# Second-pass schedule: node work of the last block, spacing of the y splits in the opening, and the place of the output epilogue on the vector engine

A Trainium2 kernel in raw Bass, reviewed for correctness before it was run.

## The reference

~~~python
import numpy as np
import jax
import jax.numpy as jnp
def _softmax(x, axis=-1):
    return jax.nn.softmax(x, axis=axis)
def _gelu(x):
    return jax.nn.gelu(x, approximate=True)
def _silu(x):
    return jax.nn.silu(x)
def _sigmoid(x):
    return jax.nn.sigmoid(x)
def _layernorm(x, axis=-1, eps=1e-05):
    m = jnp.mean(x, axis=axis, keepdims=True)
    v = jnp.var(x, axis=axis, keepdims=True)
    return (x - m) / jnp.sqrt(v + eps)
def _scatter_add(tgt, idx, src, axis=0):
    return tgt.at[idx].add(src)
def _segment_sum(src, seg, n):
    return jax.ops.segment_sum(src, seg, n)
kernel_name = 'mk_adj_preln_d2_adj_r2_fa40a3'
def setup_inputs(seed: int=0):
    np.random.seed(seed)
    _w = jnp.asarray
    def _rec_inputs():
        import jax
        import jax.numpy as jnp
        _gk = jax.random.key(seed)
        x = -0.0005207 + 1.001 * jax.random.normal(jax.random.fold_in(_gk, 1), (4096, 128), jnp.float32)
        _a = jax.random.bernoulli(jax.random.fold_in(_gk, 2), 0.000488281, (4096, 4096))
        _a = jnp.logical_or(_a, jnp.eye(4096, dtype=bool))
        _af = _a.astype(jnp.float32)
        _af = _af * jax.random.uniform(jax.random.fold_in(_gk, 3), (4096, 4096), jnp.float32, 0.05, 1)
        adj = _af
        return (x, adj)
    x, adj = _rec_inputs()
    def _L0_gnn_setup():
        import jax, jax.numpy as jnp
        import numpy as np
        N = 4096
        D = 128
        L = 3
        def _cxin_conv(x, a, eps, W, b):
            ax = a @ x
            h = ax + (1.0 + eps[0]) * ax
            for i in range(L):
                h = jax.nn.relu(h @ W[i].T + b[i])
            return h
        key = jax.random.key(seed)
        ks = jax.random.split(key, 8)
        s = 1.0 / np.sqrt(D)
        return {'x1': jax.random.normal(ks[0], (N, D), jnp.float32), 'x2': jax.random.normal(ks[1], (N, D), jnp.float32), 'G1': jax.random.uniform(ks[2], (N, N), jnp.float32), 'G2': jax.random.uniform(ks[3], (N, N), jnp.float32), 'eps1': jnp.zeros((1,), jnp.float32), 'eps2': jnp.zeros((1,), jnp.float32), 'W1': jax.random.normal(ks[4], (L, D, D), jnp.float32) * s, 'b1': jnp.zeros((L, D), jnp.float32), 'W2': jax.random.normal(ks[5], (L, D, D), jnp.float32) * s, 'b2': jnp.zeros((L, D), jnp.float32), 'Wm': jax.random.normal(ks[6], (D, 2 * D), jnp.float32) * (1.0 / np.sqrt(2 * D)), 'bm': jnp.zeros((D,), jnp.float32)}
    _L0_gnn_all = _L0_gnn_setup()
    _L0_gnn_in = {k: v for k, v in _L0_gnn_all.items() if k in ('x2', 'eps1', 'eps2', 'W1', 'b1', 'W2', 'b2', 'Wm', 'bm')}
    del _L0_gnn_all
    def _L1_gnn_setup():
        import jax, jax.numpy as jnp
        import numpy as np
        N = 10000
        D = 128
        F = 128
        K = F // 8
        key = jax.random.key(seed)
        k1, k2, k3, k4, k5 = jax.random.split(key, 5)
        h = jax.random.normal(k1, (N, D), dtype=jnp.float32)
        adj = jax.random.uniform(k2, (N, N), dtype=jnp.float32)
        W1 = jax.random.normal(k3, (D, K), dtype=jnp.float32) * 0.05
        W2 = jax.random.normal(k4, (K, D, F), dtype=jnp.float32) * 0.05
        b = jax.random.normal(k5, (K, F), dtype=jnp.float32) * 0.05
        return {'h': h, 'adj': adj, 'W1': W1, 'W2': W2, 'b': b}
    _L1_gnn_all = _L1_gnn_setup()
    _L1_gnn_in = {k: v for k, v in _L1_gnn_all.items() if k in ('W1', 'W2', 'b')}
    del _L1_gnn_all
    return {'x': x, 'adj': adj, 'L0_gnn_x2': _L0_gnn_in['x2'], 'L0_gnn_eps1': _L0_gnn_in['eps1'], 'L0_gnn_eps2': _L0_gnn_in['eps2'], 'L0_gnn_W1': _L0_gnn_in['W1'], 'L0_gnn_b1': _L0_gnn_in['b1'], 'L0_gnn_W2': _L0_gnn_in['W2'], 'L0_gnn_b2': _L0_gnn_in['b2'], 'L0_gnn_Wm': _L0_gnn_in['Wm'], 'L0_gnn_bm': _L0_gnn_in['bm'], 'L1_gnn_W1': _L1_gnn_in['W1'], 'L1_gnn_W2': _L1_gnn_in['W2'], 'L1_gnn_b': _L1_gnn_in['b']}
def reference(x, adj, L0_gnn_x2, L0_gnn_eps1, L0_gnn_eps2, L0_gnn_W1, L0_gnn_b1, L0_gnn_W2, L0_gnn_b2, L0_gnn_Wm, L0_gnn_bm, L1_gnn_W1, L1_gnn_W2, L1_gnn_b):
    import jax
    import jax.numpy as jnp
    def _L0_gnn_ref(x1, x2, G1, G2, eps1, eps2, W1, b1, W2, b2, Wm, bm):
        import jax, jax.numpy as jnp
        import numpy as np
        N = 4096
        D = 128
        L = 3
        def _cxin_conv(x, a, eps, W, b):
            ax = a @ x
            h = ax + (1.0 + eps[0]) * ax
            for i in range(L):
                h = jax.nn.relu(h @ W[i].T + b[i])
            return h
        out1 = _cxin_conv(x1, G1, eps1, W1, b1)
        out2 = _cxin_conv(x2, G2, eps2, W2, b2)
        merged = jnp.concatenate((out1, out2), axis=1)
        return merged @ Wm.T + bm
    def _L1_gnn_ref(h, adj, W1, W2, b):
        import jax, jax.numpy as jnp
        import numpy as np
        N = 10000
        D = 128
        F = 128
        K = F // 8
        node = h @ W1
        hw = jnp.einsum('nc,kcf->nkf', h, W2)
        x = jnp.einsum('nk,nkf->nf', node, hw)
        x = adj @ x
        x = x + node @ b
        return jax.nn.relu(x)
    h = jnp.maximum(_layernorm(x, axis=-1), 0.0)
    x = x + _L0_gnn_ref(h, L0_gnn_x2, adj, adj, L0_gnn_eps1, L0_gnn_eps2, L0_gnn_W1, L0_gnn_b1, L0_gnn_W2, L0_gnn_b2, L0_gnn_Wm, L0_gnn_bm)
    h = jnp.maximum(_layernorm(x, axis=-1), 0.0)
    x = x + _L1_gnn_ref(h, adj, L1_gnn_W1, L1_gnn_W2, L1_gnn_b)
    return x
_drawn_inputs = setup_inputs
def setup_inputs(seed=0):
    import zlib
    import numpy as np
    out = dict(_drawn_inputs(seed))
    spreads = {'L0_gnn_b1': (0.0, 0.1), 'L0_gnn_b2': (0.0, 0.1), 'L0_gnn_bm': (0.0, 0.1)}
    factors = {}
    for name, (base, spread) in spreads.items():
        noise = np.random.default_rng([zlib.crc32(name.encode()), seed]).standard_normal(out[name].shape)
        drawn = base * np.exp(spread * noise) if base else spread * noise
        out[name] = jnp.asarray(drawn.astype(out[name].dtype))
    for name, factor in factors.items():
        out[name] = (out[name] * factor).astype(out[name].dtype)
    return out
~~~

## The kernel before

This version passed the check below.

~~~python
from contextlib import ExitStack
import concourse.bass as bass
from concourse import mybir
F32 = mybir.dt.float32
F32R = mybir.dt.float32r
ALU = mybir.AluOpType
ACT = mybir.ActivationFunctionType
P = 128
D = 128
BLOCK = 512
TILES = BLOCK // P
PER_CHUNK = 2
RAW_RING = 8
RING = 4
LAG = 3
LAYERS = 3
BRANCHES = 2
LN_EPS = 1e-5
LN_STEPS = 9
FIRST_PASS = {"mlp": (1, 2, 3), "merge": 5, "turn": 8, "aux": 10, "pair": lambda n: 11 + n // 4}
SECOND_PASS = {"mlp": (3, 5, 8), "merge": 11, "turn": 15, "aux": 17, "pair": lambda n: 18 + n // 3}
def plan(steps):
    by_chunk = {}
    for chunk, step in steps:
        by_chunk.setdefault(chunk, []).append(step)
    return by_chunk
def two_layer_graph_kernel(nc, x, adj_t, x2, square_w, small_w, basis_w, row_w, pair_w, out):
    N = x.shape[0]
    NODE_TILES = N // P
    BLOCKS = N // BLOCK
    CHUNKS = NODE_TILES // PER_CHUNK
    K = basis_w.shape[0]
    QK = BLOCK // D
    QUARTERS = K // QK
    BANKS = TILES * QUARTERS
    AUX = D + K
    PAIRS = BLOCKS // 2
    MERGE = BRANCHES * LAYERS * D
    SUM_STEPS = QUARTERS + 1
    LATE = CHUNKS - BLOCK // P // PER_CHUNK
    opening = ([(0, c) for c in range(LATE)] + [(1, c) for c in range(LATE)]
               + [(0, c) for c in range(LATE, CHUNKS)] + [(1, c) for c in range(LATE, CHUNKS)])
    END_OF_0 = opening.index((0, CHUNKS - 1))
    x_tiles = x.rearrange("(t p) d -> p t d", p=P)
    x2_tiles = x2.rearrange("(t p) d -> p t d", p=P)
    out_tiles = out.rearrange("(b t p) d -> b p t d", p=P, t=TILES)
    x0_dram = nc.dram_tensor("x0_kept", (P, NODE_TILES, D), F32, kind="Internal").ap()
    node_b_dram = nc.dram_tensor("node_b_kept", (P, NODE_TILES, D), F32, kind="Internal").ap()
    BATCHES = (range(0, 1), range(1, 4), range(4, BLOCKS))
    BATCH_OF = [n for n, groups in enumerate(BATCHES) for _ in groups]
    def batch_tiles(n):
        return slice(BATCHES[n][0] * TILES, (BATCHES[n][-1] + 1) * TILES)
    def tiles_of(g):
        return slice(g * TILES, (g + 1) * TILES)
    with ExitStack() as ctx:
        def sb(name, shape, dt=F32, within=ctx):
            return within.enter_context(nc.sbuf_tensor(name, shape, dt))
        def sem(name):
            return ctx.enter_context(nc.semaphore(name))
        adj_raw = sb("adj_raw", [P, RAW_RING, PER_CHUNK * BLOCK])
        adj_hi = sb("adj_hi", [P, RING, PER_CHUNK * BLOCK], F32R)
        adj_lo = sb("adj_lo", [P, RING, PER_CHUNK * BLOCK], F32R)
        h_hi = sb("h_hi", [P, NODE_TILES, D], F32R)
        h_lo = sb("h_lo", [P, NODE_TILES, D], F32R)
        y_hi, y_lo = h_hi, h_lo
        y = sb("y", [P, NODE_TILES, D])
        pair_hi = sb("pair_hi", [P, K * D], F32R)
        pair_lo = sb("pair_lo", [P, K * D], F32R)
        aux_hi = sb("aux_hi", [P, AUX], F32R)
        aux_lo = sb("aux_lo", [P, AUX], F32R)
        square_hi = sb("square_hi", [P, MERGE + BRANCHES * D], F32R)
        square_lo = sb("square_lo", [P, MERGE + BRANCHES * D], F32R)
        small = sb("small", [P, K + BRANCHES * LAYERS])
        basis = sb("basis", [K, D + P])
        rows = sb("rows", [P, D + BRANCHES])
        ident = sb("ident", [P, P])
        ln_eps = sb("ln_eps", [P, 1])
        act_f32 = sb("act_f32", [P, BRANCHES, BLOCK])
        act_hi = sb("act_hi", [P, BRANCHES, BLOCK], F32R)
        act_lo = sb("act_lo", [P, BRANCHES, BLOCK], F32R)
        x0_new = sb("x0_new", [P, TILES, D])
        normed = sb("normed", [P, TILES, D])
        node_b_new = sb("node_b_new", [P, TILES, D])
        h2t_hi = sb("h2t_hi", [P, BLOCK], F32R)
        h2t_lo = sb("h2t_lo", [P, BLOCK], F32R)
        node = sb("node", [P, TILES, K])
        prod = sb("prod", [P, QUARTERS, QK, D])
        psums = sb("psums", [P, QK, D])
        halves = sb("halves", [P, NODE_TILES, 6])
        stat = sb("stat", [P, 8, NODE_TILES])
        var, std, rstd, newton, mean, mean_gap, squares, spare = (stat[:, n, :] for n in range(8))
        with ExitStack() as first_pass:
            x2_hi = sb("x2_hi", [P, NODE_TILES, D], F32R, first_pass)
            x2_lo = sb("x2_lo", [P, NODE_TILES, D], F32R, first_pass)
        x0 = sb("x0", [P, NODE_TILES, D])
        node_b = sb("node_b", [P, NODE_TILES, D])
        biased_y = node_b_new
        out_buf = [x0_new, normed]
        x2_raw = prod[:].rearrange("p q k f -> p q (k f)")
        bank = [ctx.enter_context(nc.psum_tensor(f"bank{n}", [P, BLOCK], F32)) for n in range(8)]
        acc_h, acc_x2 = bank[0], bank[1]
        acc_y = [bank[0], bank[1]]
        mlp_acc = [bank[2], bank[3]]
        pair_acc = bank[4:8]
        merged, turned = bank[4], bank[5]
        out_acc = [bank[6], bank[7]]
        raw_full = [sem(f"raw_full{n}") for n in range(RAW_RING)]
        hi_ready = sem("hi_ready")
        lo_ready = sem("lo_ready")
        chunk_used = sem("chunk_used")
        x_in = [sem(f"x_in{g}") for g in range(BLOCKS)]
        x2_in = [sem(f"x2_in{n}") for n in range(QUARTERS)]
        square_in = sem("square_in")
        small_in = sem("small_in")
        basis_in = sem("basis_in")
        rows_in = sem("rows_in")
        pair_in = sem("pair_in")
        consts = sem("consts")
        ln_step = sem("ln_step")
        ln_root = sem("ln_root")
        normed_ready = sem("normed_ready")
        h_hi_ready = sem("h_hi_ready")
        h_lo_ready = sem("h_lo_ready")
        bm_added = sem("bm_added")
        x2_hi_ready = sem("x2_hi_ready")
        x2_lo_ready = sem("x2_lo_ready")
        scale_ready = sem("scale_ready")
        w1b_done = sem("w1b_done")
        square_hi_ready = sem("square_hi_ready")
        square_lo_ready = sem("square_lo_ready")
        aux_hi_ready = sem("aux_hi_ready")
        aux_lo_ready = sem("aux_lo_ready")
        pair_hi_ready = sem("pair_hi_ready")
        pair_lo_ready = sem("pair_lo_ready")
        acc_h_done = sem("acc_h_done")
        act_f32_ready = [sem(f"act{n}_f32_ready") for n in range(BRANCHES)]
        act_hi_ready = [sem(f"act{n}_hi_ready") for n in range(BRANCHES)]
        act_lo_ready = [sem(f"act{n}_lo_ready") for n in range(BRANCHES)]
        mlp_done = [sem(f"mlp{n}_done") for n in range(BRANCHES)]
        merge_done = sem("merge_done")
        x0_ready = sem("x0_ready")
        x0_stored = sem("x0_stored")
        turn_done = sem("turn_done")
        h2t_hi_ready = sem("h2t_hi_ready")
        h2t_lo_ready = sem("h2t_lo_ready")
        aux_done = sem("aux_done")
        node_ready = sem("node_ready")
        node_b_stored = sem("node_b_stored")
        pair_done = sem("pair_done")
        prod_done = sem("prod_done")
        sum_step = sem("sum_step")
        y_hi_ready = sem("y_hi_ready")
        y_lo_ready = sem("y_lo_ready")
        kept_in = [sem("kept_in0"), sem("kept_in1")]
        accy_out = sem("accy_out")
        back_done = sem("back_done")
        biased = sem("biased")
        out_ready = sem("out_ready")
        out_stored = [sem(f"out_stored{n}") for n in range(2)]
        block = ctx.enter_context(nc.Block())
        @block.sync
        def _(sp):
            def load_chunk(sequence, source, c):
                slot = c % RAW_RING
                sp.dma_start(adj_raw[:, slot, :], adj_t[source, c]).then_inc(raw_full[slot], 16)
            def slot_free(blk, c):
                sp.wait_ge(lo_ready, blk * CHUNKS + c - RAW_RING + 1)
            def load_x(g):
                sp.dma_start(y[:, tiles_of(g), :], x_tiles[:, tiles_of(g), :]).then_inc(x_in[g], 16)
            def load_x2(g):
                if g >= QUARTERS:
                    sp.wait_ge(x2_lo_ready, g - QUARTERS + 1)
                slot = g % QUARTERS
                sp.dma_start(x2_raw[:, slot, :].rearrange("p (t d) -> p t d", t=TILES),
                             x2_tiles[:, tiles_of(g), :]).then_inc(x2_in[slot], 16)
            for g in range(BLOCKS):
                load_x(g)
                if g < QUARTERS:
                    load_x2(g)
                if g == 0:
                    load_chunk(0, 0, 0)
                    load_chunk(0, 0, 1)
                if g == 1:
                    load_chunk(0, 0, 2)
                    load_chunk(0, 0, 3)
            for c in range(RING, CHUNKS):
                if c >= RAW_RING:
                    slot_free(0, c)
                load_chunk(0, 0, c)
                if c >= RAW_RING and c - RAW_RING + QUARTERS < BLOCKS:
                    load_x2(c - RAW_RING + QUARTERS)
            sp.wait_ge(x2_lo_ready, BLOCKS)
            sp.dma_start(prod[:].rearrange("p q k f -> p (q k f)"), pair_w).then_inc(pair_in, 16)
            with sp.Fori(0, BLOCKS - 1) as b:
                for c in range(CHUNKS):
                    slot_free(b + 1, c)
                    load_chunk(b + 1, b + 1, c)
            def load_kept(part, tiles):
                sp.dma_start(x0[:, tiles, :], x0_dram[:, tiles, :]).then_inc(kept_in[part], 16)
                sp.dma_start(node_b[:, tiles, :], node_b_dram[:, tiles, :]).then_inc(kept_in[part], 16)
            LAST = BLOCKS - 1
            for at, (b, c) in enumerate(opening):
                slot_free(BLOCKS, at)
                sp.dma_start(adj_raw[:, at % RAW_RING, :], adj_t[b, c]).then_inc(raw_full[at % RAW_RING], 16)
                if at == RAW_RING + RING:
                    sp.wait_ge(chunk_used, BLOCKS * CHUNKS)
                    sp.wait_ge(x0_stored, 16 * LAST)
                    sp.wait_ge(node_b_stored, 16 * LAST)
                    load_kept(0, slice(0, LAST * TILES))
                if at == 2 * CHUNKS - 4:
                    sp.wait_ge(x0_stored, 16 * BLOCKS)
                    sp.wait_ge(node_b_stored, 16 * BLOCKS)
                    load_kept(1, tiles_of(LAST))
            def store(b, parity):
                sp.wait_ge(out_ready, b + 2)
                sp.dma_start(out_tiles[b], out_buf[parity][:]).then_inc(out_stored[parity], 16)
            def second_pass_block(b, parity):
                for c in range(CHUNKS):
                    slot_free(b + BLOCKS, c)
                    load_chunk(b + BLOCKS, b, c)
                    if c == CHUNKS - 4:
                        store(b - 2, parity)
            with sp.Fori(0, PAIRS - 1) as pair:
                second_pass_block(pair * 2 + 2, 0)
                second_pass_block(pair * 2 + 3, 1)
            store(BLOCKS - 2, 0)
            store(BLOCKS - 1, 1)
            for parity in range(2):
                sp.wait_ge(out_stored[parity], 16 * (PAIRS + 1))
        @block.gpsimd
        def _(pool):
            nc.gpsimd.memset(ln_eps[:], LN_EPS).then_inc(consts, 1)
            nc.gpsimd.memset(ident[:], 0.0).then_inc(consts, 1)
            pool.wait_ge(consts, 2)
            nc.gpsimd.affine_select(out=ident[:], in_=ident[:], compare_op=ALU.not_equal, fill=1.0, base=0,
                                    pattern=[[-1, P]], channel_multiplier=1).then_inc(consts, 1)
            def add_bm(g):
                pool.wait_ge(normed_ready, g + 1)
                bm = rows[:, 0:D].rearrange("p (o d) -> p o d", o=1).to_broadcast([P, TILES, D])
                nc.gpsimd.tensor_tensor(y[:, tiles_of(g), :], y[:, tiles_of(g), :], bm, ALU.add).then_inc(bm_added, 1)
            for g in range(BLOCKS):
                pool.wait_ge(x2_hi_ready, g + 1)
                slot = x2_raw[:, g % QUARTERS, :].rearrange("p (t d) -> p t d", t=TILES)
                nc.gpsimd.tensor_tensor(x2_lo[:, tiles_of(g), :], slot, x2_hi[:, tiles_of(g), :].bitcast(F32),
                                        ALU.subtract).then_inc(x2_lo_ready, 1)
                if g == 0:
                    pool.dma_start(act_f32[:].rearrange("p b n -> p (b n)"), square_w).then_inc(square_in, 16)
                    pool.dma_start(small[:], small_w).then_inc(small_in, 16)
                    pool.dma_start(basis[:], basis_w).then_inc(basis_in, 16)
                    pool.dma_start(rows[:], row_w.rearrange("(o e) -> o e", o=1).to_broadcast([P, D + BRANCHES])
                                   ).then_inc(rows_in, 16)
                if g == 2:
                    pool.wait_ge(rows_in, 16)
                if g >= 2:
                    add_bm(g - 2)
            add_bm(BLOCKS - 2)
            add_bm(BLOCKS - 1)
            for n in range(QUARTERS):
                cols = slice(n * BLOCK, (n + 1) * BLOCK)
                pool.wait_ge(pair_hi_ready, n + 1)
                nc.gpsimd.tensor_tensor(pair_lo[:, cols], prod[:, n, :, :].rearrange("p k f -> p (k f)"),
                                        pair_hi[:, cols].bitcast(F32), ALU.subtract).then_inc(pair_lo_ready, 1)
            nc.gpsimd.memset(psums[:, 0, 0:1], 0.0).then_inc(sum_step, SUM_STEPS)
            def keep(b):
                pool.wait_ge(x0_ready, b + 1)
                pool.wait_ge(node_ready, b * 2 + 2)
                t = bass.ds(b * TILES, TILES)
                pool.dma_start(x0_dram[:, t, :], x0_new[:]).then_inc(x0_stored, 16)
                pool.dma_start(node_b_dram[:, t, :], node_b_new[:]).then_inc(node_b_stored, 16)
            def sum_tile(b, j):
                banks = b * BANKS + j * QUARTERS + 1
                steps = (b * TILES + (j + 1)) * SUM_STEPS
                pool.wait_ge(prod_done, banks + 2)
                pool.wait_ge(sum_step, steps)
                nc.gpsimd.tensor_tensor(psums[:], prod[:, 0], prod[:, 1], ALU.add).then_inc(sum_step, 1)
                for q in range(2, QUARTERS):
                    pool.wait_ge(prod_done, banks + q + 1)
                    pool.wait_ge(sum_step, steps + q - 1)
                    nc.gpsimd.tensor_tensor(psums[:], psums[:], prod[:, q], ALU.add).then_inc(sum_step, 1)
                pool.wait_ge(sum_step, steps + QUARTERS - 1)
                nc.gpsimd.tensor_tensor(psums[:, 0:2], psums[:, 0:2], psums[:, 2:4], ALU.add).then_inc(sum_step, 1)
                pool.wait_ge(sum_step, steps + QUARTERS)
                nc.gpsimd.tensor_tensor(y[:, bass.ds(b * TILES + j, 1), :], psums[:, 0:1], psums[:, 1:2],
                                        ALU.add).then_inc(sum_step, 1)
            with pool.Fori(0, BLOCKS) as b:
                keep(b)
                for j in range(TILES):
                    if j == TILES - 1:
                        pool.wait_ge(x0_stored, b * 16 + 16)
                        pool.wait_ge(node_b_stored, b * 16 + 16)
                    sum_tile(b, j)
        @block.scalar
        def _(sc):
            def adj_hi_part(blk, c, held=True):
                rounds = CHUNKS // RAW_RING
                sc.wait_ge(raw_full[c % RAW_RING], (blk * rounds + c // RAW_RING + 1) * 16)
                if held:
                    sc.wait_ge(chunk_used, blk * CHUNKS + c - RING + 1)
                nc.scalar.activation(adj_hi[:, c % RING, :], adj_raw[:, c % RAW_RING, :], ACT.Copy).then_inc(hi_ready, 1)
            def root(n, tiles=slice(0, TILES)):
                sc.wait_ge(ln_step, n * LN_STEPS + 5)
                nc.scalar.activation(std[:, tiles], var[:, tiles], ACT.Sqrt).then_inc(ln_root, 1)
            def take_act(source, br, func, **affine):
                nc.scalar.activation(act_f32[:, br, :], source, func, **affine).then_inc(act_f32_ready[br], 1)
                nc.scalar.activation(act_hi[:, br, :], source, func, **affine).then_inc(act_hi_ready[br], 1)
            def take_acc(b, br):
                if br == 0:
                    sc.wait_ge(acc_h_done, b + 1)
                else:
                    sc.wait_ge(chunk_used, (b + 1) * CHUNKS)
                take_act((acc_h, acc_x2)[br][:], br, ACT.Copy, scale=rows[:, D + br:D + br + 1])
            def mlp_relu(b, layer):
                for br in range(BRANCHES):
                    sc.wait_ge(mlp_done[br], b * LAYERS + layer + 1)
                    at = K + br * LAYERS + layer
                    take_act(mlp_acc[br][:], br, ACT.Relu, bias=small[:, at:at + 1])
            def take_turned(b):
                sc.wait_ge(turn_done, b + 1)
                nc.scalar.activation(h2t_hi[:], turned[:], ACT.Relu).then_inc(h2t_hi_ready, 1)
            def take_aux(b):
                sc.wait_ge(sum_step, (b * TILES + 1) * SUM_STEPS)
                for half in range(2):
                    got = mlp_acc[half][:, 0:2 * AUX].rearrange("p (t c) -> p t c", t=2)
                    t = slice(2 * half, 2 * half + 2)
                    sc.wait_ge(aux_done, b * 2 + half + 1)
                    nc.scalar.activation(node_b_new[:, t, :], got[:, :, 0:D], ACT.Copy)
                    nc.scalar.activation(node[:, t, :], got[:, :, D:AUX], ACT.Copy).then_inc(node_ready, 1)
            def node_work(b, at):
                return plan([(LAG - 1, lambda: take_acc(b, 0)), (LAG - 1, lambda: take_acc(b, 1))]
                            + [(LAG + at["mlp"][n], lambda n=n: mlp_relu(b, n)) for n in range(LAYERS)]
                            + [(LAG + at["merge"], lambda: root(b + len(BATCHES))),
                               (LAG + at["turn"], lambda: take_turned(b)),
                               (LAG + at["aux"], lambda: take_aux(b))])
            sc.wait_ge(consts, 3)
            nc.scalar.activation(spare[:, 0:1], ln_eps[:], ACT.Sqrt)
            def x2_hi_part(g):
                sc.wait_ge(x2_in[g % QUARTERS], (g // QUARTERS + 1) * 16)
                nc.scalar.activation(x2_hi[:, tiles_of(g), :],
                                     x2_raw[:, g % QUARTERS, :].rearrange("p (t d) -> p t d", t=TILES),
                                     ACT.Copy).then_inc(x2_hi_ready, 1)
            def h_hi_part(g):
                sc.wait_ge(normed_ready, g + 1)
                nc.scalar.activation(h_hi[:, tiles_of(g), :], normed[:], ACT.Relu).then_inc(h_hi_ready, 1)
            x2_hi_part(0)
            root(0, batch_tiles(0))
            for c in range(CHUNKS):
                g = c // 2
                adj_hi_part(0, c, held=c >= RING)
                if c == 0:
                    h_hi_part(0)
                if c == 1:
                    root(1, batch_tiles(1))
                if c == 5:
                    root(2, batch_tiles(2))
                if g + 1 < BLOCKS:
                    if c % 2 == 0:
                        x2_hi_part(g + 1)
                    else:
                        h_hi_part(g + 1)
                if c == 8:
                    sc.wait_ge(square_in, 16)
                    nc.scalar.activation(square_hi[:], act_f32[:].rearrange("p b n -> p (b n)"),
                                         ACT.Copy).then_inc(square_hi_ready, 1)
                if c == 10:
                    sc.wait_ge(small_in, 16)
                    nc.scalar.activation(aux_hi[:, D:AUX], small[:, 0:K], ACT.Copy).then_inc(aux_hi_ready, 1)
                    sc.wait_ge(w1b_done, 1)
                    nc.scalar.activation(aux_hi[:, 0:D], bank[2][:, 0:D], ACT.Copy).then_inc(aux_hi_ready, 1)
            sc.wait_ge(scale_ready, 1)
            sc.wait_ge(square_lo_ready, 1)
            def pair_hi_part():
                sc.wait_ge(pair_in, 16)
                for n in range(QUARTERS):
                    nc.scalar.activation(pair_hi[:, n * BLOCK:(n + 1) * BLOCK],
                                         prod[:, n, :, :].rearrange("p k f -> p (k f)"),
                                         ACT.Copy).then_inc(pair_hi_ready, 1)
            pair_hi_part()
            with sc.Fori(0, BLOCKS - 1) as b:
                work = node_work(b, FIRST_PASS)
                for c in range(CHUNKS):
                    adj_hi_part(b + 1, c)
                    for step in work.get(c, []):
                        step()
            def y_hi_part(g):
                sc.wait_ge(sum_step, (g * TILES + TILES + 1) * SUM_STEPS)
                sc.wait_ge(chunk_used, (BLOCKS - 1) * CHUNKS + (g + 1) * TILES // PER_CHUNK)
                nc.scalar.activation(y_hi[:, tiles_of(g), :], y[:, tiles_of(g), :], ACT.Copy).then_inc(y_hi_ready, 1)
            def take_accy(b, parity, chunks):
                sc.wait_ge(chunk_used, chunks)
                nc.scalar.activation(act_f32[:, parity, :], acc_y[parity][:], ACT.Copy).then_inc(accy_out, 1)
            work = node_work(BLOCKS - 1, SECOND_PASS)
            for at in range(2 * CHUNKS):
                adj_hi_part(BLOCKS, at)
                if at < BLOCKS - 1:
                    y_hi_part(at)
                for step in work.get(at, []):
                    step()
                if at == LATE + LATE - 1:
                    y_hi_part(BLOCKS - 1)
                if at == 2 * CHUNKS - 1:
                    take_accy(0, 0, BLOCKS * CHUNKS + END_OF_0 + 1)
            def second_pass_block(b, parity):
                for c in range(CHUNKS):
                    adj_hi_part(b + BLOCKS, c)
                    if c == LAG - 1:
                        take_accy(b - 1, 1 - parity, (b + BLOCKS) * CHUNKS)
            with sc.Fori(0, PAIRS - 1) as pair:
                second_pass_block(pair * 2 + 2, 0)
                second_pass_block(pair * 2 + 3, 1)
            take_accy(BLOCKS - 1, 1, 2 * BLOCKS * CHUNKS)
        @block.vector
        def _(ve):
            def adj_lo_part(blk, c, held=True):
                ve.wait_ge(hi_ready, blk * CHUNKS + c + 1)
                if held:
                    ve.wait_ge(chunk_used, blk * CHUNKS + c - RING + 1)
                nc.vector.tensor_tensor(adj_lo[:, c % RING, :], adj_raw[:, c % RAW_RING, :],
                                        adj_hi[:, c % RING, :].bitcast(F32), ALU.subtract).then_inc(lo_ready, 1)
            def row_stats(n, rows, tiles):
                at = n * LN_STEPS
                for j in range(tiles.start, tiles.stop):
                    done = nc.vector.bn_stats(halves[:, j, :], rows[:, j, :])
                done.then_inc(ln_step, 1)
                ve.wait_ge(ln_step, at + 1)
                halves_t = halves[:, tiles, :]
                nc.vector.tensor_tensor(mean[:, tiles], halves_t[:, :, 1], halves_t[:, :, 4], ALU.add)
                nc.vector.tensor_tensor(mean_gap[:, tiles], halves_t[:, :, 1], halves_t[:, :, 4], ALU.subtract)
                nc.vector.tensor_tensor(squares[:, tiles], halves_t[:, :, 2], halves_t[:, :, 5],
                                        ALU.add).then_inc(ln_step, 1)
                ve.wait_ge(ln_step, at + 2)
                nc.vector.tensor_scalar(mean[:, tiles], mean[:, tiles], 0.5, None, ALU.mult)
                nc.vector.scalar_tensor_tensor(mean_gap[:, tiles], mean_gap[:, tiles], 0.25, mean_gap[:, tiles],
                                               ALU.mult, ALU.mult).then_inc(ln_step, 1)
                ve.wait_ge(ln_step, at + 3)
                nc.vector.scalar_tensor_tensor(squares[:, tiles], squares[:, tiles], 1.0 / D, mean_gap[:, tiles],
                                               ALU.mult, ALU.add).then_inc(ln_step, 1)
                ve.wait_ge(ln_step, at + 4)
                nc.vector.tensor_scalar(var[:, tiles], squares[:, tiles], LN_EPS, None, ALU.add).then_inc(ln_step, 1)
            def row_scale(n, tiles):
                at = n * LN_STEPS + 5
                r, t = rstd[:, tiles], newton[:, tiles]
                ve.wait_ge(ln_root, n + 1)
                nc.vector.reciprocal(r, std[:, tiles]).then_inc(ln_step, 1)
                ve.wait_ge(ln_step, at + 1)
                nc.vector.tensor_tensor(t, r, r, ALU.mult).then_inc(ln_step, 1)
                ve.wait_ge(ln_step, at + 2)
                nc.vector.scalar_tensor_tensor(t, t, -0.5, var[:, tiles], ALU.mult, ALU.mult).then_inc(ln_step, 1)
                ve.wait_ge(ln_step, at + 3)
                nc.vector.scalar_tensor_tensor(r, t, 1.5, r, ALU.add, ALU.mult).then_inc(ln_step, 1)
                ve.wait_ge(ln_step, at + 4)
            def normalize(rows, tiles):
                for j in range(TILES):
                    col = slice(tiles.start + j, tiles.start + j + 1)
                    done = nc.vector.tensor_scalar(normed[:, j, :], rows[:, tiles.start + j, :], mean[:, col],
                                                   rstd[:, col], ALU.subtract, ALU.mult)
                done.then_inc(normed_ready, 1)
            def act_lo_part(b, n):
                for br in range(BRANCHES):
                    ve.wait_ge(act_f32_ready[br], b * (LAYERS + 1) + n + 1)
                    ve.wait_ge(act_hi_ready[br], b * (LAYERS + 1) + n + 1)
                    nc.vector.tensor_tensor(act_lo[:, br, :], act_f32[:, br, :], act_hi[:, br, :].bitcast(F32),
                                            ALU.subtract).then_inc(act_lo_ready[br], 1)
            def add_residual(b):
                ve.wait_ge(merge_done, b + 1)
                ve.wait_ge(sum_step, (b * TILES + 1) * SUM_STEPS)
                nc.vector.tensor_tensor(x0_new[:], merged[:].rearrange("p (t d) -> p t d", t=TILES),
                                        y[:, bass.ds(b * TILES, TILES), :], ALU.add).then_inc(x0_ready, 1)
                ve.wait_ge(x0_ready, b + 1)
                row_stats(b + len(BATCHES), x0_new[:], slice(0, TILES))
            def scale_x0(b):
                row_scale(b + len(BATCHES), slice(0, TILES))
                normalize(x0_new[:], slice(0, TILES))
            def h2t_lo_part(b):
                ve.wait_ge(h2t_hi_ready, b + 1)
                nc.vector.scalar_tensor_tensor(h2t_lo[:], turned[:], 0.0, h2t_hi[:].bitcast(F32), ALU.max,
                                               ALU.subtract).then_inc(h2t_lo_ready, 1)
            def weigh(b, n):
                j, q = n // QUARTERS, n % QUARTERS
                ve.wait_ge(pair_done, b * BANKS + n + 1)
                ve.wait_ge(node_ready, b * 2 + j // 2 + 1)
                ve.wait_ge(sum_step, (b * TILES + j) * SUM_STEPS + max(q, 1))
                coef = node[:, j, q * QK:(q + 1) * QK].rearrange("p (k o) -> p k o", o=1).to_broadcast([P, QK, D])
                nc.vector.tensor_tensor(prod[:, q], pair_acc[q][:].rearrange("p (k f) -> p k f", k=QK), coef,
                                        ALU.mult).then_inc(prod_done, 1)
            def node_work(b, at, end):
                return plan([(LAG, lambda: act_lo_part(b, 0))]
                            + [(LAG + at["mlp"][n], lambda n=n: act_lo_part(b, n + 1)) for n in range(LAYERS)]
                            + [(LAG + at["merge"], lambda: add_residual(b)),
                               (LAG + at["merge"] + 1, lambda: scale_x0(b)),
                               (LAG + at["turn"], lambda: h2t_lo_part(b))]
                            + [(min(LAG + at["pair"](n), end), lambda n=n: weigh(b, n)) for n in range(BANKS)])
            nc.vector.memset(spare[:, 1:2], 0.0).then_inc(prod_done, 1)
            nc.vector.memset(spare[:, 2:3], 0.0).then_inc(out_ready, 1)
            for parity in range(2):
                nc.vector.memset(spare[:, 3 + parity:4 + parity], 0.0).then_inc(out_stored[parity], 16)
            def x_stats(n):
                for g in BATCHES[n]:
                    ve.wait_ge(x_in[g], 16)
                row_stats(n, y[:], batch_tiles(n))
            def h_lo_part(g):
                ve.wait_ge(h_hi_ready, g + 1)
                nc.vector.scalar_tensor_tensor(h_lo[:, tiles_of(g), :], normed[:], 0.0,
                                               h_hi[:, tiles_of(g), :].bitcast(F32), ALU.max,
                                               ALU.subtract).then_inc(h_lo_ready, 1)
            x_stats(0)
            row_scale(0, batch_tiles(0))
            normalize(y[:], tiles_of(0))
            for c in range(CHUNKS):
                g = c // 2
                adj_lo_part(0, c, held=c >= RING)
                if c == 0:
                    h_lo_part(0)
                    x_stats(1)
                if c == 1:
                    row_scale(1, batch_tiles(1))
                if c == 4:
                    x_stats(2)
                if c == 5:
                    row_scale(2, batch_tiles(2))
                if c % 2 == 0 and g > 0:
                    h_lo_part(g)
                if c % 2 == 1 and g + 1 < BLOCKS:
                    ve.wait_ge(h_lo_ready, g + 1)
                    normalize(y[:], tiles_of(g + 1))
            ve.wait_ge(rows_in, 16)
            nc.vector.tensor_scalar(rows[:, D:D + BRANCHES], rows[:, D:D + BRANCHES], 2.0, None,
                                    ALU.add).then_inc(scale_ready, 1)
            ve.wait_ge(square_hi_ready, 1)
            nc.vector.tensor_tensor(square_lo[:], act_f32[:].rearrange("p b n -> p (b n)"),
                                    square_hi[:].bitcast(F32), ALU.subtract).then_inc(square_lo_ready, 1)
            ve.wait_ge(aux_hi_ready, 2)
            nc.vector.tensor_tensor(aux_lo[:, D:AUX], small[:, 0:K], aux_hi[:, D:AUX].bitcast(F32), ALU.subtract)
            nc.vector.tensor_tensor(aux_lo[:, 0:D], bank[2][:, 0:D], aux_hi[:, 0:D].bitcast(F32),
                                    ALU.subtract).then_inc(aux_lo_ready, 1)
            ve.wait_ge(bm_added, BLOCKS)
            with ve.Fori(0, BLOCKS - 1) as b:
                work = node_work(b, FIRST_PASS, CHUNKS - 1)
                for c in range(CHUNKS):
                    adj_lo_part(b + 1, c)
                    for step in work.get(c, []):
                        step()
            def y_lo_part(g):
                ve.wait_ge(y_hi_ready, g + 1)
                nc.vector.tensor_tensor(y_lo[:, tiles_of(g), :], y[:, tiles_of(g), :],
                                        y_hi[:, tiles_of(g), :].bitcast(F32), ALU.subtract).then_inc(y_lo_ready, 1)
            def finish(b, parity):
                t = bass.ds(b * TILES, TILES)
                ve.wait_ge(back_done, b + 1)
                nc.vector.tensor_tensor(biased_y[:], out_acc[parity][:].rearrange("p (t d) -> p t d", t=TILES),
                                        node_b[:, t, :], ALU.add).then_inc(biased, 1)
                ve.wait_ge(biased, b + 1)
                ve.wait_ge(out_stored[parity], (b - parity) * 8 + 16)
                nc.vector.scalar_tensor_tensor(out_buf[parity][:], biased_y[:], 0.0, x0[:, t, :], ALU.max,
                                               ALU.add).then_inc(out_ready, 1)
            work = node_work(BLOCKS - 1, SECOND_PASS, 2 * CHUNKS - 1)
            for at in range(2 * CHUNKS):
                adj_lo_part(BLOCKS, at)
                if at < BLOCKS - 1:
                    y_lo_part(at)
                for step in work.get(at, []):
                    step()
                if at == LATE + LATE - 1:
                    y_lo_part(BLOCKS - 1)
            for part in range(2):
                ve.wait_ge(kept_in[part], 32)
            finish(0, 0)
            def second_pass_block(b, parity):
                for c in range(CHUNKS):
                    adj_lo_part(b + BLOCKS, c)
                    if c == LAG + 2:
                        finish(b - 1, 1 - parity)
            with ve.Fori(0, PAIRS - 1) as pair:
                second_pass_block(pair * 2 + 2, 0)
                second_pass_block(pair * 2 + 3, 1)
            finish(BLOCKS - 1, 1)
        @block.tensor
        def _(pe):
            def exact(acc, hi, lo, right_hi, right_lo, start, stop):
                nc.tensor.matmul(acc, hi, right_hi, start=start, stop=False)
                nc.tensor.matmul(acc, hi, right_lo, start=False, stop=False)
                return nc.tensor.matmul(acc, lo, right_hi, start=False, stop=stop)
            def times_adj(acc, hi, lo, c, slot):
                for n in range(PER_CHUNK):
                    k = c * PER_CHUNK + n
                    cols = slice(n * BLOCK, (n + 1) * BLOCK)
                    done = exact(acc[:], hi[:, k, :], lo[:, k, :], adj_hi[:, slot, cols], adj_lo[:, slot, cols],
                                 start=(k == 0), stop=(k == NODE_TILES - 1))
                return done
            def first_pass_chunk(blk, c, before=None):
                pe.wait_ge(lo_ready, blk * CHUNKS + c + 1)
                if c == 0 and before is not None:
                    pe.wait_ge(act_hi_ready[0], before * (LAYERS + 1) + 1)
                done = times_adj(acc_h, h_hi, h_lo, c, c % RING)
                if c == CHUNKS - 1:
                    done.then_inc(acc_h_done, 1)
                if c == 0 and before is not None:
                    pe.wait_ge(act_hi_ready[1], before * (LAYERS + 1) + 1)
                times_adj(acc_x2, x2_hi, x2_lo, c, c % RING).then_inc(chunk_used, 1)
            def first_chunk_of_all():
                pe.wait_ge(lo_ready, 1)
                pe.wait_ge(x2_lo_ready, 1)
                times_adj(acc_x2, x2_hi, x2_lo, 0, 0)
                pe.wait_ge(h_lo_ready, 1)
                times_adj(acc_h, h_hi, h_lo, 0, 0).then_inc(chunk_used, 1)
            def mlp_layer(b, layer):
                for br in range(BRANCHES):
                    w = slice((br * LAYERS + layer) * D, (br * LAYERS + layer + 1) * D)
                    pe.wait_ge(act_lo_ready[br], b * (LAYERS + 1) + layer + 1)
                    exact(mlp_acc[br][:], square_hi[:, w], square_lo[:, w], act_hi[:, br, :], act_lo[:, br, :],
                          start=True, stop=True).then_inc(mlp_done[br], 1)
            def merge(b):
                for br in range(BRANCHES):
                    pe.wait_ge(act_lo_ready[br], (b + 1) * (LAYERS + 1))
                pe.wait_ge(prod_done, b * BANKS + 1)
                for j in range(TILES):
                    cols = slice(j * P, (j + 1) * P)
                    for br in range(BRANCHES):
                        w = slice(MERGE + br * D, MERGE + (br + 1) * D)
                        done = exact(merged[:, cols], act_hi[:, br, cols], act_lo[:, br, cols], square_hi[:, w],
                                     square_lo[:, w], start=(br == 0), stop=(br == BRANCHES - 1))
                done.then_inc(merge_done, 1)
            def turn(b):
                pe.wait_ge(normed_ready, b + BLOCKS + 1)
                for j in range(TILES):
                    done = nc.tensor.transpose(turned[:, j * P:(j + 1) * P], normed[:, j, :], ident[:])
                done.then_inc(turn_done, 1)
            def aux(b):
                pe.wait_ge(h2t_lo_ready, b + 1)
                for j in range(TILES):
                    at = (j % 2) * AUX
                    cols = slice(j * P, (j + 1) * P)
                    done = exact(mlp_acc[j // 2][:, at:at + AUX], h2t_hi[:, cols], h2t_lo[:, cols], aux_hi[:],
                                 aux_lo[:], start=True, stop=True)
                    if j % 2 == 1:
                        done.then_inc(aux_done, 1)
            def pair_bank(b, n):
                j, q = n // QUARTERS, n % QUARTERS
                cols, part = slice(j * P, (j + 1) * P), slice(q * BLOCK, (q + 1) * BLOCK)
                if n >= QUARTERS:
                    pe.wait_ge(prod_done, b * BANKS + n - QUARTERS + 2)
                exact(pair_acc[q][:], h2t_hi[:, cols], h2t_lo[:, cols], pair_hi[:, part], pair_lo[:, part],
                      start=True, stop=True).then_inc(pair_done, 1)
            def node_work(b, at):
                return plan([(at["mlp"][n], lambda n=n: mlp_layer(b, n)) for n in range(LAYERS)]
                            + [(at["merge"], lambda: merge(b)),
                               (at["turn"], lambda: turn(b)),
                               (at["aux"], lambda: aux(b))]
                            + [(at["pair"](n), lambda n=n: pair_bank(b, n)) for n in range(BANKS)])
            first_chunk_of_all()
            for c in range(1, CHUNKS):
                if c % 2 == 0:
                    pe.wait_ge(h_lo_ready, c // 2 + 1)
                    pe.wait_ge(x2_lo_ready, c // 2 + 1)
                first_pass_chunk(0, c)
                if c == 4:
                    pe.wait_ge(basis_in, 16)
                    nc.tensor.matmul(bank[2][:, 0:D], basis[:, D:D + P], basis[:, 0:D], start=True,
                                     stop=True).then_inc(w1b_done, 1)
            pe.wait_ge(square_lo_ready, 1)
            pe.wait_ge(aux_lo_ready, 1)
            with pe.Fori(0, BLOCKS - 1) as b:
                work = node_work(b, FIRST_PASS)
                for c in range(CHUNKS):
                    first_pass_chunk(b + 1, c, before=b)
                    if c == FIRST_PASS["pair"](0):
                        pe.wait_ge(pair_lo_ready, QUARTERS)
                    for step in work.get(c, []):
                        step()
            def second_pass_chunk(parity, c, at, used):
                pe.wait_ge(lo_ready, used + 1)
                times_adj(acc_y[parity], y_hi, y_lo, c, at % RING).then_inc(chunk_used, 1)
            def turn_back(b, parity):
                pe.wait_ge(accy_out, b + 1)
                pe.wait_ge(out_ready, b - parity + 1)
                for j in range(TILES):
                    cols = slice(j * P, (j + 1) * P)
                    done = nc.tensor.transpose(out_acc[parity][:, cols], act_f32[:, parity, cols], ident[:])
                done.then_inc(back_done, 1)
            work = node_work(BLOCKS - 1, SECOND_PASS)
            for at, (b, c) in enumerate(opening):
                if c % 2 == 0:
                    pe.wait_ge(y_lo_ready, c // 2 + 1)
                if c == 0:
                    pe.wait_ge(act_hi_ready[b], (BLOCKS - 1) * (LAYERS + 1) + 1)
                second_pass_chunk(b, c, at, BLOCKS * CHUNKS + at)
                for step in work.get(at, []):
                    step()
            turn_back(0, 0)
            def second_pass_block(b, parity):
                for c in range(CHUNKS):
                    second_pass_chunk(parity, c, c, (b + BLOCKS) * CHUNKS + c)
                    if c == 1:
                        turn_back(b - 1, 1 - parity)
            with pe.Fori(0, PAIRS - 1) as pair:
                second_pass_block(pair * 2 + 2, 0)
                second_pass_block(pair * 2 + 3, 1)
            turn_back(BLOCKS - 1, 1)
def kernel(**inputs):
    import numpy as np
    import concourse.bacc as bacc
    from concourse.bass_utils import run_bass_kernel_spmd
    def plain(a):
        return np.ascontiguousarray(a)
    adj = np.asarray(inputs["adj"])
    n = adj.shape[0]
    blocks, chunks = n // BLOCK, n // (P * PER_CHUNK)
    adj_t = adj.reshape(blocks, BLOCK, chunks, PER_CHUNK, P).transpose(0, 2, 4, 3, 1)
    w1, w2 = np.asarray(inputs["L0_gnn_W1"]), np.asarray(inputs["L0_gnn_W2"])
    wm = np.asarray(inputs["L0_gnn_Wm"])
    node_w = np.asarray(inputs["L1_gnn_W1"])
    arrays = {
        "x": plain(inputs["x"]),
        "adj_t": plain(adj_t).reshape(blocks, chunks, P, PER_CHUNK * BLOCK),
        "x2": plain(inputs["L0_gnn_x2"]),
        "square_w": plain(np.concatenate([w1.transpose(2, 0, 1).reshape(D, -1), w2.transpose(2, 0, 1).reshape(D, -1),
                                          wm[:, :D].T, wm[:, D:].T], axis=1)),
        "small_w": plain(np.concatenate([node_w, np.asarray(inputs["L0_gnn_b1"]).T,
                                         np.asarray(inputs["L0_gnn_b2"]).T], axis=1)),
        "basis_w": plain(np.concatenate([np.asarray(inputs["L1_gnn_b"]), node_w.T], axis=1)),
        "row_w": plain(np.concatenate([np.asarray(inputs["L0_gnn_bm"]), np.asarray(inputs["L0_gnn_eps1"]),
                                       np.asarray(inputs["L0_gnn_eps2"])])),
        "pair_w": plain(np.asarray(inputs["L1_gnn_W2"]).transpose(1, 0, 2)).reshape(D, -1),
    }
    nc = bacc.Bacc("TRN2", target_bir_lowering=False, num_devices=1)
    args = [nc.dram_tensor(name, a.shape, mybir.dt.from_np(a.dtype), kind="ExternalInput").ap()
            for name, a in arrays.items()]
    out = nc.dram_tensor("out", (n, D), F32, kind="ExternalOutput").ap()
    two_layer_graph_kernel(nc, *args, out)
    result = run_bass_kernel_spmd(nc, [arrays], core_ids=[0])
    return result.results[0]["out"]
~~~

## The change

The change smooths the start and the steady state of the second adjacency pass. The last block's node work moves one chunk earlier. The hi/lo splits of `y` are issued every second chunk, just before TensorE needs them, instead of one per chunk at the start. The epilogue `finish` runs one block later, at chunk 1 of block b+2, so VectorE does not wait for a fresh transpose. A wait on `out_ready` keeps consecutive epilogues apart on their shared scratch.

~~~diff
--- before.py
+++ after.py
@@ -17,9 +17,9 @@
 BRANCHES = 2
 LN_EPS = 1e-5
 LN_STEPS = 9
 FIRST_PASS = {"mlp": (1, 2, 3), "merge": 5, "turn": 8, "aux": 10, "pair": lambda n: 11 + n // 4}
-SECOND_PASS = {"mlp": (3, 5, 8), "merge": 11, "turn": 15, "aux": 17, "pair": lambda n: 18 + n // 3}
+SECOND_PASS = {"mlp": (2, 4, 7), "merge": 10, "turn": 14, "aux": 16, "pair": lambda n: 17 + n // 3}
 def plan(steps):
     by_chunk = {}
     for chunk, step in steps:
         by_chunk.setdefault(chunk, []).append(step)
@@ -40,8 +40,9 @@
     LATE = CHUNKS - BLOCK // P // PER_CHUNK
     opening = ([(0, c) for c in range(LATE)] + [(1, c) for c in range(LATE)]
                + [(0, c) for c in range(LATE, CHUNKS)] + [(1, c) for c in range(LATE, CHUNKS)])
     END_OF_0 = opening.index((0, CHUNKS - 1))
+    y_parts_at = [0, 1] + [2 * g - 1 for g in range(2, BLOCKS - 1)] + [2 * LATE - 1]
     x_tiles = x.rearrange("(t p) d -> p t d", p=P)
     x2_tiles = x2.rearrange("(t p) d -> p t d", p=P)
     out_tiles = out.rearrange("(b t p) d -> b p t d", p=P, t=TILES)
     x0_dram = nc.dram_tensor("x0_kept", (P, NODE_TILES, D), F32, kind="Internal").ap()
@@ -390,14 +391,12 @@
                 nc.scalar.activation(act_f32[:, parity, :], acc_y[parity][:], ACT.Copy).then_inc(accy_out, 1)
             work = node_work(BLOCKS - 1, SECOND_PASS)
             for at in range(2 * CHUNKS):
                 adj_hi_part(BLOCKS, at)
-                if at < BLOCKS - 1:
-                    y_hi_part(at)
+                if at in y_parts_at:
+                    y_hi_part(y_parts_at.index(at))
                 for step in work.get(at, []):
                     step()
-                if at == LATE + LATE - 1:
-                    y_hi_part(BLOCKS - 1)
                 if at == 2 * CHUNKS - 1:
                     take_accy(0, 0, BLOCKS * CHUNKS + END_OF_0 + 1)
             def second_pass_block(b, parity):
                 for c in range(CHUNKS):
@@ -545,8 +544,9 @@
                                         y_hi[:, tiles_of(g), :].bitcast(F32), ALU.subtract).then_inc(y_lo_ready, 1)
             def finish(b, parity):
                 t = bass.ds(b * TILES, TILES)
                 ve.wait_ge(back_done, b + 1)
+                ve.wait_ge(out_ready, b + 1)
                 nc.vector.tensor_tensor(biased_y[:], out_acc[parity][:].rearrange("p (t d) -> p t d", t=TILES),
                                         node_b[:, t, :], ALU.add).then_inc(biased, 1)
                 ve.wait_ge(biased, b + 1)
                 ve.wait_ge(out_stored[parity], (b - parity) * 8 + 16)
@@ -554,25 +554,23 @@
                                                ALU.add).then_inc(out_ready, 1)
             work = node_work(BLOCKS - 1, SECOND_PASS, 2 * CHUNKS - 1)
             for at in range(2 * CHUNKS):
                 adj_lo_part(BLOCKS, at)
-                if at < BLOCKS - 1:
-                    y_lo_part(at)
+                if at in y_parts_at:
+                    y_lo_part(y_parts_at.index(at))
                 for step in work.get(at, []):
                     step()
-                if at == LATE + LATE - 1:
-                    y_lo_part(BLOCKS - 1)
             for part in range(2):
                 ve.wait_ge(kept_in[part], 32)
-            finish(0, 0)
             def second_pass_block(b, parity):
                 for c in range(CHUNKS):
                     adj_lo_part(b + BLOCKS, c)
-                    if c == LAG + 2:
-                        finish(b - 1, 1 - parity)
+                    if c == 1:
+                        finish(b - 2, parity)
             with ve.Fori(0, PAIRS - 1) as pair:
                 second_pass_block(pair * 2 + 2, 0)
                 second_pass_block(pair * 2 + 3, 1)
+            finish(BLOCKS - 2, 0)
             finish(BLOCKS - 1, 1)
         @block.tensor
         def _(pe):
             def exact(acc, hi, lo, right_hi, right_lo, start, stop):
~~~

## The check

The check is the build for the chip, then a run in the instruction-level simulator with its race detector on. The run must end, and the outputs must be finite and agree with the reference within bounds. The ways it can end:

A. it passes
B. a data race: two accesses to the same memory (SBUF, PSUM or DRAM) that nothing orders, a PSUM bank conflict among them
C. a semaphore race: a wait that different increments can meet, or an increment or clear that is not ordered with a wait and can change what the wait sees
D. deadlock or hang: instructions wait on each other for ever, whether the build finds the cycle, the simulator stops, or the run times out
E. NaN or inf turns up in an output or on the way
F. wrong values: finite, but they differ from the reference by more than the check allows
G. a read of memory that was never written or still holds another tile's data, or an access out of bounds
H. the build refuses the kernel: no space, an operand or instruction that the hardware rules do not allow, or a check of the builder such as low-precision accumulation
I. the chip stops the program with an error

## The review, before the run

Sizes: BLOCKS 8, CHUNKS 16, LATE 14, BANKS 16, SUM_STEPS 5, PAIRS 4. `opening` has 32 entries: block 0 at 0–13 and 28–29, block 1 at 14–27 and 30–31.

**y splits.** `y_parts_at` is [0, 1, 3, 5, 7, 9, 11, 27], eight distinct places for eight groups. TensorE waits `y_lo_ready >= c // 2 + 1`: it needs parts 1 to 7 at positions 0, 2, 4, 6, 8, 10, 12, and part 8 at 28. VectorE makes them at 0, 1, 3, 5, 7, 9, 11 and 27.
- For parts 2 to 8 the producer stands one place before its consumer, and VectorE at place `at` needs only opening chunk `at-4`. No cycle arises.
- Overwriting `h_hi`, which aliases `y_hi`, is still guarded by `chunk_used >= 112 + 2(g+1)`.

**Last group at 27.** `y_hi_part(7)` now precedes the steps at 27, so no step it needs may stand there.
- It needs `sum_step` 165, hence all 16 `weigh` calls. They stand at 3+17+n//3, which is 20 to 25.
- The last `pair_bank` stands at 22. ScalarE can therefore block at 27 safely.

**SECOND_PASS minus one.** Each TensorE step was checked against its producers.
- `mlp_layer(7, 0)` at 2 waits for `act_lo_part` at VectorE 3. That needs `chunk_used >= 128`, the end of the first pass, and `take_acc` at ScalarE 2.
- mlp at 4 and 7 needs VectorE 5 and 7, which need TensorE steps at 2 and 4. Merge at 10 needs VectorE 10.
- Turn at 14 needs `scale_x0` at 14, which needs merge at 10. Aux at 16 needs `h2t_lo_part` at 17, which needs turn at 14.
- `pair_bank(4)` at 18 needs `weigh(0)` at 20, which needs only chunk 16, pair 0 and `take_aux` at 19.
- All distances except those to the y splits are as before.

**finish order and counts.** The loop runs blocks 2 to 7, calling `finish(0)` to `finish(5)`. Then come 6 and 7: eight calls, in order, with the right parity. `out_ready` is 1 from the memset plus one per finish. The new `out_ready >= b + 1` is met exactly by `finish(b-1)`. It orders the rewrite of `biased_y` after its last read, which matters for the back-to-back calls 6 and 7.

**Least trusted: `pe.wait_ge(out_ready, b - parity + 1)` in `turn_back`.** For even b it demands `finish(b-1)`, which is now late.
- `turn_back(2, 0)` runs on TensorE at block 3, chunk 1, and needs `out_ready` 3, thus `finish(1)`. VectorE runs that at block 3, chunk 1, after `adj_lo_part` has released that chunk. `finish(1)` needs `back_done` 2, from TensorE block 2, chunk 1. No cycle.
- `turn_back(6, 0)` needs 7, given by `finish(5)` at block 7, chunk 1.
- `turn_back(7, 1)` needs 7, already given before `finish(6)`.
- For odd b the wait means `finish(b-2)`, exactly the last reader of that bank.
- Banks 6 and 7 are thus never rewritten before they are read. `turn_back(0, 0)` follows the last `weigh` through `sum_step`, `y_hi_part(7)` and `accy_out`.

**Stores.** `store(b-2)` at SP chunk 12 of block b needs `finish(b-2)`, at VectorE chunk 1 of the same block.
- `finish(3)` needs `out_stored[1]` 32, given by `store(1)` in SP block 3.
- `finish(6)` needs 64: 16 plus stores 0, 2, 4. `finish(7)` likewise, with stores 1, 3, 5.
- The final waits of 80 equal 16 plus four stores.

**Reused buffers.** `kept_in` is still awaited before the loop, so `x0`, `node_b` and the scratch in `node_b_new` and `x0_new` are ready. The last part's loads follow the stores of block 7. `act_f32` is rewritten only after `turn_back` has read it, through `chunk_used`.

**Numerics, shapes, space.** No arithmetic, tile or operand changes. `b - 2` in the loop is the same kind of index expression that SP already uses.

Chances: A 90%, B 3%, C 2%, D 3%, E 0.3%, F 0.8%, G 0.4%, H 0.4%, I 0.1%.
Forecast: A.

## The result

The version passed the check.

## An earlier try

An earlier version of this change failed with a data race:

~~~text
RaceCondition: Single-core race (core 0)
WRITE(node_b_new) without proper synchronization with prior op READ(node_b_new) which is DVE instruction #751, but this WRITE is only synchronized with DVE instructions through #750.
Prior Instruction I-2450 : DVE TensorScalarPtr wait:S[out_stored0]>=64 out=[dt.float32@x0_new_set:[[512, 128], [1, 512]]] in=[dt.float32@node_b_new_set:[[512, 128], [1, 512]], 0, dt.float32@x0_set+3072:[[4096, 128], [1, 512]]] op0=AluOpType.max reverse0=False op1=AluOpType.add reverse1=False apply_transpose=False is_tensor_scalar_addr=False is_scalar_tensor_tensor=True is_tensor_tensor_scan=False negate_second_output=False  update:S[out_ready]++1
Current Instruction I-2452 : DVE TensorTensor wait:S[back_done]>=8 out=[dt.float32@node_b_new_set:[[512, 128], [1, 512]]] in=[dt.float32@bank7_set:[[512, 128], [1, 512]], dt.float32@node_b_set+3584:[[4096, 128], [1, 512]]] op=AluOpType.add  update:S[biased]++1
~~~

From that version to this one:

~~~diff
--- before.py
+++ after.py
@@ -545,6 +545,7 @@
             def finish(b, parity):
                 t = bass.ds(b * TILES, TILES)
                 ve.wait_ge(back_done, b + 1)
+                ve.wait_ge(out_ready, b + 1)
                 nc.vector.tensor_tensor(biased_y[:], out_acc[parity][:].rearrange("p (t d) -> p t d", t=TILES),
                                         node_b[:, t, :], ALU.add).then_inc(biased, 1)
                 ve.wait_ge(biased, b + 1)
~~~

## Which parts matter

Each of these was run through the same check:

- the change without its part at lines 21 to 21 (from `SECOND_PASS = {"mlp": (3, 5, 8), "merge": 11, "turn": 15, "aux": 17, "`) of the kernel before: passed the check
- the change without its part at lines 549 to 549 (from `nc.vector.tensor_tensor(biased_y[:], out_acc[parity][:].rearrange("p (`) of the kernel before: failed with a data race ("RaceCondition: Single-core race (core 0) / WRITE(node_b_new) without proper synchronization with prior op READ(node_b_new) which is DVE instruction #751, but this WRITE is only synchronized with DVE instructions through #750. / Prior Instruction I-2450 : DVE TensorScalarPtr wait:S[out_stored0]>=64 out=[dt.float32@x0_new_set:[[512, 128], [1, 512]]] in=[dt.float32@node_b_new_set:[[512, 128], [1, 512]], 0, dt.float32@x0_set+3072:[[4096, 128], [1, 512]]] op0=AluOpType.max reverse0=False op1=AluOpType.add reverse1=False apply_transpose=False is_tensor_scalar_")

## Why

The version stands on semaphore order that survives moving `finish`. The two failed runs show that without one of its lines the check fails.

**The epilogue scratch.** `biased_y = node_b_new` is one buffer for all eight epilogues. Each `finish` writes it with a `tensor_tensor` and reads it in the following `scalar_tensor_tensor`. In the failing report, `x0_set+3072` is 6·4·128, so the read is that of block 6. `node_b_set+3584` and `back_done>=8` belong to block 7. These are the two calls after the loop, `finish(BLOCKS - 2, 0)` and `finish(BLOCKS - 1, 1)`, with nothing between them.

The wait `biased >= b + 1` inside `finish(6)` covers that call's write but not its read, which fits "only synchronized with DVE instructions through #750". Nor does `back_done >= 8` help. Its producer `turn_back(7, 1)` waits for `out_ready >= 7`, which is the memset plus `finish(0)` to `finish(5)`.

The new `ve.wait_ge(out_ready, b + 1)` asks for 8 at b = 7, which is the memset plus seven finishes, so it includes the read of `finish(6)`. The earlier try and the run without this part failed with the same report.

**Why the old position needed no such wait.** `finish(6)` stood at chunk 5 of block 7, with more `adj_lo_part` calls after it. `back_done` 8 depended on the last `chunk_used`, hence on `lo_ready` increments that VectorE made after that read. Calls in the loop still have a chain of this kind, and the report names only the pair 6 and 7.

**PSUM banks 6 and 7.** `turn_back` keeps `pe.wait_ge(out_ready, b - parity + 1)`. For odd b from 3 up this is met by `finish(b-2)`, the last reader of that bank. For even b from 2 up it asks for `finish(b-1)`, which now runs later; for b = 0 and 1 the memset's increment meets it. TensorE stops after chunk 1 of block 3 for `finish(1)`, which VectorE reaches at chunk 1 of the same block, after releasing that chunk. `finish(1)` needs `back_done` 2, given in TensorE's block 2, so no cycle closes.

With TensorE stopped there, `chunk_used` has grown by 2 in that block. `adj_lo_part` at chunk 6 needs 3. Calling `finish(b - 2, parity)` at chunk 6 or later would therefore deadlock (not run).

**Output buffers.** `finish(6)` and `finish(7)` each need `out_stored` 64, which is 16 plus three stores. Those stores are issued in the loop. The final waits of 80 are met by the two stores after it.

**The y splits.** Places 0, 1, 3, 5, 7, 9, 11 and 27 serve TensorE's needs at 0, 2, 4, 6, 8, 10, 12 and 28. At 27 the split now stands before the steps of that place. The last `weigh` stands at 25, or at 26 with the old table, so both are clear. A table with `weigh` at 27 would put it behind `y_lo_part(7)` on VectorE, which waits through `y_hi_part(7)` and `sum_step` for that same `weigh`: a deadlock (not run).

**The schedule table.** The change without the new `SECOND_PASS` also passed, so the shift by one is not needed for correctness.

**Other slips.** `out_ready >= b` would leave the race, and `out_ready >= b + 2` would make `finish` wait for its own increment (neither run).

**Not settled.** No run shown measures whether the schedule is faster, or tries the y split places alone.

## On a chip

The pass does not show whether the schedule is faster on a chip, nor whether the missing wait would have damaged data there. The Trainium skill's page "VectorE: DVE Perf Modes" reports stale reads between consecutive Vector ops without a semaphore, but that is a read after a write; the hazard here is a write after a read, and nothing shown measures it.

## The review in hindsight

The forecast was right. The deciding step was: "It orders the rewrite of `biased_y` after its last read, which matters for the back-to-back calls 6 and 7." That names the very pair in the failing report, and the count "met exactly by `finish(b-1)`" is correct. The work on `turn_back` closed the other risk of the late epilogue.

One statement is too broad: "All distances except those to the y splits are as before." `take_acc` stays at place 2 and `act_lo_part(b, 0)` at place 3, while `mlp_layer` for layer 0 moves from 3 to 2, so that distance shrank. The review's own bullet on `mlp_layer(7, 0)` had already shown this to be harmless.

The review also did not say why calls inside the loop would be ordered without the new wait, or how far the position of `finish` could slip before the ring of four blocks it.

## What to carry to other kernels

When an operation that shares one scratch buffer is moved later in a software pipeline, look at the calls drained after the loop. Work that used to stand between two calls may have supplied their ordering by accident. Count whether the second call's wait includes the last reader of the scratch in the first, and not merely its writer; program order on one engine did not satisfy the race detector here.
